# A change to a kernel

A Trainium2 kernel in raw Bass. Each change is traced through the code before it is run; then its result is given, and at the end why.

## The inputs

From the reference program:

~~~python
kernel_name = 'mk_decoder_preln_d2_seqx_r4_52ee72'
~~~

The reference program's inputs, by name, type and shape:

~~~text
x: float32 [2, 512, 512]
ctx_2048: float32 [2, 1024, 512]
L0_attn_Wq: float32 [512, 512]
L0_attn_Wk: float32 [512, 512]
L0_attn_Wv: float32 [512, 512]
L0_attn_Wo: float32 [512, 512]
L0_xattn_wq: float32 [512, 512]
L0_xattn_bq: float32 [512]
L0_xattn_wkv: float32 [1024, 512]
L0_xattn_bkv: float32 [1024]
L0_xattn_wp: float32 [512, 512]
L0_xattn_bp: float32 [512]
L0_ffn_wg: float32 [8, 512]
L0_ffn_w1: float32 [8, 512, 704]
L0_ffn_w2: float32 [8, 352, 512]
L1_attn_w_project: float32 [1536, 512]
L1_attn_w_out: float32 [512, 512]
L1_xattn_q_w: float32 [512, 2048]
L1_xattn_q_b: float32 [2048]
L1_xattn_k_w: float32 [512, 2048]
L1_xattn_k_b: float32 [2048]
L1_xattn_v_w: float32 [512, 2048]
L1_xattn_v_b: float32 [2048]
L1_xattn_ki_w: float32 [512, 2048]
L1_xattn_ki_b: float32 [2048]
L1_xattn_vi_w: float32 [512, 2048]
L1_xattn_vi_b: float32 [2048]
L1_xattn_o_w: float32 [2048, 512]
L1_xattn_o_b: float32 [512]
L1_xattn_nq_s: float32 [2048]
L1_xattn_nkt_s: float32 [2048]
L1_xattn_nki_s: float32 [2048]
L1_ffn_sw1: float32 [2, 512, 352]
L1_ffn_sb1: float32 [2, 352]
L1_ffn_sw2: float32 [2, 352, 512]
L1_ffn_sb2: float32 [2, 512]
L1_ffn_rw1: float32 [32, 512, 352]
L1_ffn_rb1: float32 [32, 352]
L1_ffn_rw2: float32 [32, 352, 512]
L1_ffn_rb2: float32 [32, 512]
L1_ffn_router_w: float32 [512, 32]
L1_ffn_router_b: float32 [32]
~~~

## The kernel

This version passes the check below. Parts that the changes do not touch are left out, as marked.

~~~python
from contextlib import ExitStack
import numpy as np
import concourse.bass as bass
from concourse import mybir
P = 128
B, S, D = 2, 512, 512
T = B * S
NT = T // P
KC = D // P
H = 16
DH = D // H
HPC = P // DH
# ... lines 13 to 177 left out
        def _(sp):
            if rope:
                sp.dma_start(cos[:, :], rope[0]).then_inc(r_loaded, 16)
                sp.dma_start(sin[:, :], rope[1]).then_inc(r_loaded, 16)
                sp.dma_start(swap[:, :], rope[2]).then_inc(r_loaded, 16)
            sp.dma_start(wos[:, :, :], wo.rearrange("(k p) n -> p k n", p=P)).then_inc(wo_loaded, 16)
            sp.dma_start(masks[:, :], mask).then_inc(wo_loaded, 16)
            sp.wait_ge(wo_loaded, 32)
        @block.tensor
        def _(pe):
            def swap_pairs(j):
                pe.wait_ge(copied, j + 1)
                if j == 0:
                    pe.wait_ge(r_loaded, 48)
                if j >= 2:
                    pe.wait_ge(sin_done, j - 1)
                nc.tensor.matmul(g.ps[:, 4 + j % 2, :], swap[:, :], raw[:, j % RAW, :], start=True,
                                 stop=True).then_inc(swapped, 1)
            for j, (c, b, dst, part) in enumerate(units):
                if j % 8 == 0:
                    pe.wait_ge(w_loaded[part], 16)
                if j >= 4:
                    pe.wait_ge(copied, j - 3)
                for k in range(KC):
                    mm = nc.tensor.matmul(g.ps[:, j % 4, :], w[:, k, part * D + c * P:part * D + (c + 1) * P],
                                          g.xt[:, k, b * S:(b + 1) * S], start=(k == 0), stop=(k == KC - 1))
                mm.then_inc(made, 1)
                if rope and j >= 1:
                    swap_pairs(j - 1)
            if rope:
                swap_pairs(len(units) - 1)
            pe.wait_ge(w_loaded[2], 16)
            for t in range(NT):
                if t >= 2:
                    pe.wait_ge(v_copied, t - 1)
                for k in range(KC):
                    mm = nc.tensor.matmul(g.ps[:, 6 + t % 2, :], g.xt[:, k, t * P:(t + 1) * P], w[:, k, 2 * D:3 * D],
                                          start=(k == 0), stop=(k == KC - 1))
                mm.then_inc(v_made, 1)
        @block.scalar
        def _(act):
            for j, (c, b, dst, part) in enumerate(units):
                act.wait_ge(made, j + 1)
                if rope and j >= RAW:
                    act.wait_ge(cos_done, j - RAW + 1)
                    act.wait_ge(swapped, j - RAW + 1)
                out = raw[:, j % RAW, :] if rope else dst[:, b * KC + c, :]
                nc.scalar.activation(out, g.ps[:, j % 4, :], ACT.Copy,
                                     scale=DH ** -0.5 if part == 0 else 1.0).then_inc(copied, 1)
            for t in range(NT):
                b, kb = divmod(t, S // P)
                act.wait_ge(v_made, t + 1)
                nc.scalar.activation(v[:, b * KC:(b + 1) * KC, kb, :],
                                     g.ps[:, 6 + t % 2, :].rearrange("p (c d) -> p c d", c=KC),
                                     ACT.Copy).then_inc(v_copied, 1)
        if rope:
            @block.gpsimd
            def _(pool):
                pool.wait_ge(r_loaded, 48)
                for j in range(len(units)):
                    pool.wait_ge(copied, j + 1)
                    if j >= 2:
                        pool.wait_ge(rotated, j - 1)
                    nc.gpsimd.tensor_tensor(rc[:, j % 2, :], raw[:, j % RAW, :], cos[:, :],
                                            ALU.mult).then_inc(cos_done, 1)
            @block.vector
            def _(dve):
                dve.wait_ge(r_loaded, 48)
                for j, (c, b, dst, part) in enumerate(units):
                    dve.wait_ge(swapped, j + 1)
                    nc.vector.tensor_tensor(rs[:, j % 2, :], g.ps[:, 4 + j % 2, :], sin[:, :],
                                            ALU.mult).then_inc(sin_done, 1)
                    dve.wait_ge(sin_done, j + 1)
                    dve.wait_ge(cos_done, j + 1)
                    nc.vector.tensor_tensor(dst[:, b * KC + c, :], rc[:, j % 2, :], rs[:, j % 2, :],
                                            ALU.add).then_inc(rotated, 1)
def attention_core(nc, g, st, qt, kt, v, ot, nkt, masks=None):
    causal = masks is not None
    NI, U, QB = B * KC, HPC * (S // P), S // P
    NK = nkt * P
# ... lines 258 to 267 stand in the diff
    high = [parts[:, 0, :], parts[:, 2:2 + KB, :].rearrange("p a n -> p (a n)")]
    low = [parts[:, 1, :], parts[:, 2 + KB:2 + 2 * KB, :].rearrange("p a n -> p (a n)")]
    moves = []
    for r, (qp, kp) in enumerate(((0, 0), (1, 0), (0, 1), (1, 1))):
        if KB == 1:
            moves.append((r, slice(0, 2), slice(qp, 3 + kp, 2 + kp - qp)))
        else:
            moves.append((r, slice(0, 1), slice(qp, qp + 1)))
            moves.append((r, slice(1, 1 + KB), slice(2 + KB * kp, 2 + KB * (kp + 1))))
    PACK = 16 * len(moves)
    vm = st.sbuf("vm", [P, nkt, P])
    prob = g.xt[:, :, :].rearrange("p k (a n) -> p (k a) n", n=NK)
    pt = st.sbuf("pt", [P, 2, nkt, S])
    nmax, rsum, rinv = st.sbuf("nmax", [P, PR]), st.sbuf("rsum", [P, PR]), st.sbuf("rinv", [P, PR])
    scores = st.sem("scores")
    max_done = st.sem("max_done")
    exp_done = st.sem("exp_done")
    rinv_done = st.sem("rinv_done")
    prob_done = st.sem("prob_done")
    turned = [st.sem(f"turned{n}") for n in range(HALVES)]
    pt_done = [st.sem(f"pt_done{n}") for n in range(HALVES)]
    pv_done = st.sem("pv_done")
    ot_done = st.sem("ot_done")
    high_done = st.sem("high_done")
    low_done = st.sem("low_done")
    packed_in = [st.sem(f"packed_in{h}") for h in range(HPC)]
    vm_done = st.sem("vm_done")
    width = (lambda qb: (qb + 1) * P) if causal else (lambda qb: NK)
    def s_ps(k, n):
        return g.ps[:, sbank(k):sbank(k) + (1 if causal else 2), :].rearrange("p a n -> p (a n)")[:, 0:n]
    def t_bank(k, half):
        return 4 + k % 2 if causal else 4 + half
    with nc.Block() as block:
        @block.sync
        def _(sp):
            def pack(i, first=False):
                sp.wait_ge(low_done, 2 * i + 2)
                for h in range(HPC):
                    if not first:
                        sp.wait_ge(scores, U * (i - 1) + QB * (h + 1))
                    for r, dst, src in moves:
                        sp.dma_start(packed[r * DH:(r + 1) * DH, h, dst, :].bitcast(F32),
                                     parts[h * DH:(h + 1) * DH, src, :].bitcast(F32)).then_inc(packed_in[h], 16)
            pack(0, first=True)
            with sp.Fori(1, NI) as i:
                pack(i)
        @block.tensor
        def _(pe):
            def step(i, k, first=False, tail=False):
                u = U * i + k
                h, qb = divmod(k, QB)
                if not tail:
                    if qb == 0:
                        pe.wait_ge(packed_in[h], PACK * (i + 1))
                    if not (first and k < SB):
                        pe.wait_ge(exp_done, u - SB + 1)
                    n = width(qb)
                    for a in range(0, n, 512):
                        e = min(n, a + 512)
                        mm = nc.tensor.matmul(s_ps(k, n)[:, a:e], packed[:, h, 0, qb * P:(qb + 1) * P],
                                              packed[:, h, 1 + a // S, 0:e - a],
                                              start=True, stop=not causal)
                    if causal:
                        mm = nc.tensor.matmul(s_ps(k, n)[:, qb * P:n], g.ident[:, :], masks[:, :], start=False,
                                              stop=True)
                    mm.then_inc(scores, 1)
                kk = k - SKEW
                if first and kk < 0:
                    return
                w = u - SKEW
                if not tail or kk < U:
                    wq = kk % QB
                    pe.wait_ge(prob_done, w + 1)
                    for half in range(HALVES):
                        if causal:
                            if not (first and kk < 2):
                                pe.wait_ge(pt_done[0], w - 1)
                            tiles = range(wq + 1)
                        else:
                            if not (first and kk < 1):
# ... lines 348 to 353 left out
                if kk % QB == LAG and not (first and kk < QB):
                    hh = (kk // QB - 1) % HPC
                    heads = HPC * i + kk // QB
                    for half in range(HALVES):
                        pe.wait_ge(pt_done[half], w - LAG)
# ... lines 359 to 361 left out
                    for j in range(nkt):
                        a = j * P if causal else 0
# ... lines 364 to 371 left out
            for k in range(U, U + SKEW + LAG + 1):
                step(NI - 1, k, tail=True)
        @block.vector
        def _(dve):
# ... lines 376 to 378 left out
            def step(i, k, first=False, tail=False, last=False):
# ... lines 380 to 393 left out
                if k == SPLIT + 2 and not last:
# ... lines 395 to 398 left out
                n = wq + 1 if causal else 4
# ... lines 400 to 402 left out
                if k == SPLIT + 2 and not last:
# ... lines 404 to 416 left out
        def _(act):
# ... lines 418 to 423 left out
            def step(i, k, first=False, tail=False, last=False):
                u = U * i + k
                if not tail:
                    if k == SPLIT and not last:
# ... lines 428 to 437 left out
                    if k == SPLIT and not last:
                        high_parts(i + 1)
                kk = k - SKEW
                if not causal and not (first and kk < 0) and kk < U:
# ... lines 442 to 449 left out
                if k == SKEW + LAG + 2 and not first and not tail:
# ... lines 451 to 1748 left out
def attention_core1(nc, g, st, a, k_dram, q_dram, v_dram, rk, rq, k_scale, ot, wo, bo, o_loaded):
# ... lines 1750 to 1754 left out
    LAG = 0
# ... lines 1756 to 1789 left out
    with nc.Block() as block:
# ... lines 1791 to 1810 left out
        def _(pe):
            def step(i, n, b=0, nb=0, first=False, tail=False):
# ... lines 1813 to 1838 left out
                if nn % QB == LAG and not (first and nn < QB):
                    hs = (nn // QB - 1) % HP
                    heads = HP * i + nn // QB
                    for half in range(2):
                        pe.wait_ge(pt_done[half], w - LAG)
# ... lines 1844 to 1851 left out
            for n in range(U, U + SKEW + LAG + 1):
# ... lines 1853 to 1893 left out
        def _(act):
# ... lines 1895 to 1897 left out
            def step(i, n, b=0, nb=0, first=False, tail=False):
# ... lines 1899 to 1917 left out
                heads, rest = divmod(n - SKEW - LAG - 1, QB)
# ... lines 1919 to 1923 left out
            for j in range(B * H - HP + (U - 1 - SKEW - LAG - 1) // QB, B * H):
# ... lines 1925 to 2039 left out
~~~

## The check

Each version is built for the chip and then run in the instruction-level simulator with its race detector on. The run must end, and the outputs must be finite and agree with the reference within bounds. A version can fail by a data race, a semaphore race, a deadlock, NaN or inf, wrong values, a read of memory that it has not written, or a refusal by the build. The simulator fills memory that was never written with NaN and refuses most reads of bytes that still belong to an earlier tile.

## Change 1, to the kernel above

~~~diff
--- before.py
+++ after.py
@@ -258,10 +258,10 @@
     SB = 4 if causal else 2
     sbank = (lambda k: k % SB) if causal else (lambda k: 2 * (k % SB))
     SKEW = 5 if causal else 3
-    SPLIT = 4 if causal else 6
+    SPLIT = 3 if causal else 6
     PR = 8 if causal else 4
     HALVES = 1 if causal else 2
-    LAG = 3 if causal else 1
+    LAG = 4 if causal else 1
     KB = NK // S
     parts = st.sbuf("parts", [P, 2 + 2 * KB, S], F32R)
     packed = st.sbuf("packed", [P, HPC, 1 + KB, S], F32R)
~~~

### Trace

1. The one hunk changes two constants of `attention_core`, causal arm only.
 - `SPLIT` goes from 4 to 3. It moves the steps at which ScalarE and VectorE prepare the next group's parts, touching `parts`, `high_done`, `low_done` and the reuse of `parts` against `packed_in`.
 - `LAG` goes from 3 to 4. It touches the PE test `kk % QB == LAG`, the wait `pe.wait_ge(pt_done[half], w - LAG)`, the tail range, the ScalarE test `k == SKEW + LAG + 2`, and through these `pt`, `vm`, `pv_done` and `ot_done`.
 - The other arm keeps `SPLIT` 6 and `LAG` 1. `attention_core1` has its own `LAG = 0`, unaffected.

2. Constants: B=2, S=512, D=512, P=128, KC=4, H=16, DH=32, HPC=4. Hence NI=8, U=4*4=16 and QB=S//P=4. In the causal arm SKEW=5, HALVES=1, SB=4. No tile shape is formed from `SPLIT` or `LAG` in the printed lines, so no space total is at issue there.

3. `SPLIT`: where do the parts move? ScalarE calls `high_parts(i + 1)` at k=3 instead of k=4, and VectorE's two blocks run at k=SPLIT+2=5 instead of 6. SP needs `low_done >= 2*i + 2` and, for group i, head h, `scores >= U*(i-1) + QB*(h+1)`. For i=1, h=0 that is scores >= 4, reached once PE's k=3 has issued and completed. No cycle appears there: PE makes scores 1 to 16 of group 0 without group 1's packing, limited only by `exp_done`. The writers' waits against earlier `packed_in` lie in omitted lines, and a bound by name would be met earlier or later without a changed count. This place gives no visible fault.

4. `LAG`: for which steps does the PE block under `if kk % QB == LAG` run? Before, with LAG=3, in group 0: kk=7 (k=12), then kk=11 (k=16, which is the next group's k=0 with kk=-5, and -5 % 4 = 3). It runs once per four steps, one head each.
 After, the test is `kk % 4 == 4`. Python's modulo by 4 gives 0, 1, 2 or 3 for every integer, negatives included.

5. First trips: k=0 to 4 return early. k=5 gives kk=0, remainder 0; k=9 gives kk=4, remainder 0; k=12 gives kk=7, remainder 3. None equals 4. Middle group, i=4: k=0 to 15 gives kk=-5 to 10, remainders 3,0,1,2,3,... and none matches. Tail: `range(U, U + SKEW + LAG + 1)` is now k=16 to 25, kk=11 to 20; kk=20 has remainder 0. The longer tail does not help. The block never executes for any head.

6. What does the block hold? Its printed lines compute `hh`, `heads`, wait on `pt_done[half]`, then loop `for j in range(nkt)` with `a = j * P if causal else 0`. That is the product of transposed probabilities with `vm` over key tiles, the step that feeds `pv_done`. The matmul and its increment are in lines 364 to 371, left out, but no other printed PE place is shaped for it: the rest of `step` issues scores and the transposes behind `prob_done`. So all 32 head products vanish, and `pv_done` stays at 0.

7. Is the causal arm used? `causal = masks is not None`, and the first projection block loads `masks[:, :]` from `mask` next to `wo`, so a masked attention in this decoder exists. The other arm, LAG=1, has remainder 1 reachable and is unharmed.

8. Who waits on the missing signal? The printed lines create `pv_done` and `ot_done` separately, so an engine copies the product out of PSUM after `pv_done` and signals `ot_done`. `pt` has two slots of `nkt` tiles, so its reuse for a third head also depends on a product having read the first. The exact waits are in omitted lines. Any such wait for 1 or more is never met; the waiting engine stops in order, and then `prob_done`, `exp_done` or the later block stop too.

9. Alternative: the copy-out carried no wait. Then the PSUM bank would be read without the product and give stale values. A kernel whose PE product and copy-out are on different engines needs the wait, since the Trainium skill's overview says engines synchronise only through semaphores. So that alternative is weak.

10. Shift of the `k == SKEW + LAG + 2` block: 10 becomes 11, still below U=16, so it still runs in groups after the first. Its order against the new split is minor beside step 5.

11. Weighing: the `SPLIT` move shows no fault in printed lines. The `LAG` move makes a condition false on every schedule, removes every PV matmul of the causal attention and leaves its consumers waiting on a semaphore nobody raises. The forecast is a deadlock, with wrong or unwritten data as the distant second.

Verdict before the run: it deadlocks (chance of passing: 2 in 100).

### Result

The version deadlocked.

~~~text
DeadlockException: Deadlock detected!
simulate(): machine quiescent with 24 timeline(s) still parked — deadlock:
  core 0 I-1074: parked on SemWait { wait: SyncWait { sync_type: semaphore, id: 111, ant_name: Some("sa0_core_pv_done"), wait_mode: sem_ge_imm, wait_value: Some(1), wait_reg: None }, receive_overhead_ns: 7 }
  core 0 I-1419: parked on SemWait { wait: SyncWait { sync_type: semaphore, id: 105, ant_name: Some("sa0_core_max_done"), wait_mode: sem_ge_imm, wait_value: Some(15), wait_reg: None }, receive_overhead_ns: 4 }
  core 0 I-15882: parked on SemWait { wait: SyncWait { sync_type: semaphore, id: 114, ant_name: Some("sa0_core_low_done"), wait_mode: sem_ge_reg, wait_value: None, wait_reg: Some("SP_tmp_664") }, receive_overhead_ns: 0 }
  core 0 I-1640: parked on SemWait { wait: SyncWait { sync_type: semaphore, id: 111, ant_name: Some("sa0_core_pv_done"), wait_mode: sem_ge_imm, wait_value: Some(1), wait_reg: None }, receive_overhead_ns: 35 }
[cut]
~~~

## Trying a fix

Steps 4 to 6 found it: `LAG` 4 equals `QB`, so `kk % QB == LAG` never holds. Both printed waits on `sa0_core_pv_done` want 1; `max_done` 15 and `low_done` likely follow. The message is cut. A repair must count heads from `kk - LAG`.

~~~diff
--- before.py
+++ after.py
@@ -352,7 +352,7 @@
                                                      prob[:, kk % PR, j * P:(j + 1) * P], g.ident[:, :])
                         mm.then_inc(turned[half], 1)
-                if kk % QB == LAG and not (first and kk < QB):
-                    hh = (kk // QB - 1) % HPC
-                    heads = HPC * i + kk // QB
+                if (kk - LAG) % QB == 0 and not (first and kk < QB + LAG):
+                    hh = ((kk - LAG) // QB - 1) % HPC
+                    heads = HPC * i + (kk - LAG) // QB
                     for half in range(HALVES):
                         pe.wait_ge(pt_done[half], w - LAG)
~~~

Head 0 now runs at `kk` 8 with `hh` 0, `heads` 1 and `pt_done` at least 4; the last head runs at `kk` 20, the end of the tail. `LAG` 1 and 3 give the old numbers. The risk is a left-out wait on `pv_done` placed for `kk` 7: if an engine waits there before its share of step 8, a second deadlock appears. A left-out index by `kk // QB` could also go wrong. Passing is somewhat more likely. Chance of passing: 57 in 100.

The patched version passed the check.

The run confirms that the patched test lets every wait be met with `LAG = 4` and `SPLIT = 3`; the patched version was not run on a chip. The patch cures the fault and gives up no part of the change. "A repair must count heads from `kk - LAG`" is too strong: a `LAG` below `QB` also meets the old test, though it takes back the move to 4. The feared left-out waits did no harm. `nn % QB == LAG` has the same form, safe at 0.

## Why change 1 failed

A remainder modulo `QB` is always below `QB`, so a lag compared with one must be below it too. The rule comes from the code; the unmet wait comes from the message. Before the change 3 and 1, both below 4, kept the test reachable. A chip would be harmed too: the Trainium skill's page "Debugging Trainium Hangs" lists an unsatisfiable set of semaphore waits as a cause of hangs (not run).

The trace in hindsight. Steps 4 and 5 decided it.

Step 3 is false in "limited only by `exp_done`": PE's step also waits on `packed_in`, on `prob_done` from k=5 and on `pt_done[0]`.

Steps 6 and 8 rested on left-out lines for the product, its increment and its waiters; the message confirms waits on `pv_done`, and the passing patch, which changes only this block's test and head numbers, bears out that its left-out lines feed that semaphore. On step 9, waits on `pv_done` do exist; which of them guards the copy-out is in left-out lines. The doubts on `SPLIT` in step 3 and on the moved block in step 10 are settled for the simulator, since the patched version keeps `SPLIT = 3` and `LAG = 4`. Step 7's choice of the causal arm is supported, as the other arm was unchanged.

To carry over. When a pipeline lag is also compared with a remainder, as in `kk % QB == LAG`, check that the new value stays below the modulus, or take the remainder and the head count from `kk - LAG` and move the first-group guard with them, as `kk < QB + LAG` does; then list which steps still enter the block and which semaphore it feeds.
